# A change to a kernel

A Trainium2 kernel in raw Bass for eight cores. Each change is traced through the code before it is run; then its result is given, and at the end why.

## The inputs

From the reference program:

~~~python
kernel_name = 'mk_macaron_d2_jaxref_r8_62f761'
~~~

The reference program's inputs, by name, type and shape, before any split over the cores:

~~~text
L0_attn_x: float32 [4, 512, 128]
L0_attn_qkv_w: float32 [3072, 128]
L0_attn_out_w: float32 [128, 1024]
L0_attn_bias_p: float32 [16, 1, 1]
L0_attn_bias_a: float32 [16, 1, 1]
L0_attn_rope_freqs: float32 [32]
L0_ffn_gate_w: float32 [32, 128]
L0_ffn_gate_b: float32 [32]
L0_ffn_w1: float32 [32, 129, 512]
L0_ffn_w2: float32 [32, 513, 128]
L1_attn_Wq: float32 [128, 128]
L1_attn_Wk: float32 [128, 128]
L1_attn_Wv: float32 [128, 128]
L1_attn_Wo: float32 [128, 128]
L1_ffn_w_gate: float32 [352, 128]
L1_ffn_w_up: float32 [352, 128]
L1_ffn_w_down: float32 [128, 352]
~~~

## The kernel

This version passes the check below. Parts that the changes do not touch are left out, as marked.

~~~python
import math
from contextlib import ExitStack
import numpy as np
import concourse.bass as bass
from concourse import mybir
F32 = mybir.dt.float32
I32 = mybir.dt.int32
F32R = mybir.dt.float32r
ALU = mybir.AluOpType
ACT = mybir.ActivationFunctionType
AX = mybir.AxisListType
NCORES = 8
P = 128
B, S, D = 4, 512, 128
TB = S // P
TO = TB // 2
SO = TO * P
OWN = ((0, 3), (1, 2))
KEYS = (2 * P, 4 * P)
E, H1 = 32, 512
NJ = 4
NR = E // NJ
NC1 = H1 // P
LN_EPS = 1e-5
I4, BLK = 352, 16
I4P = 384
GR = 88
BIG = 3.0e38
WIN = S + 3 * P
NU = 8
SLOPES = [2.0 ** (-0.5 * (h + 1)) for h in range(16)]
def at(e, sem, value):
    if value <= 0:
        return
    e.wait_ge(sem, value)
class Chain:
    def __init__(self, e, sem):
        self.e, self.sem, self.n = e, sem, 0
    def __call__(self, ins):
        ins.then_inc(self.sem, 1)
        self.n += 1
        self.e.wait_ge(self.sem, self.n)
def build(nc, a, out):
    ctx = ExitStack()
    with ctx:
        def sb(name, shape, dt=F32):
            return ctx.enter_context(nc.sbuf_tensor(name, shape, dt))
        def sem(name):
            return ctx.enter_context(nc.semaphore(name))
# ... lines 50 to 58 left out
        wd = sb("wd", [P, 3, D])
        ident = sb("ident", [P, P])
        wo0 = sb("wo0", [P, 8, D])
        wqkv = sb("wqkv", [P, 8, 3, P])
# ... lines 63 to 71 left out
        CT = gat[:, 2, :].rearrange("p (t m) -> p t m", t=TB)
        scr = sb("scr", [P, 6, 512])
        SS = sb("SS", [P, 2, S])
        qcos = sb("qcos", [P, S])
        RB = sb("RB", [P, TB, P])
# ... lines 77 to 95 left out
        PS = ctx.enter_context(nc.psum_tensor("PS", [P, 8, 512], F32))
        phase1, phase2 = ExitStack(), ExitStack()
        def own(stack, name, shape, dt=F32):
            return stack.enter_context(nc.sbuf_tensor(name, shape, dt))
# ... lines 100 to 115 left out
        QS0, KH0, KL0 = (QS0_even, QS0_odd), (KH0_even, KH0_odd), (KL0_even, KL0_odd)
        EARLY_V = 4
        def V0(n):
            v = W1[:, 16 * WIN + n * S:16 * WIN + (n + 1) * S] if n < EARLY_V else gat[:, 0, :]
            return v.rearrange("p (k m) -> p k m", k=4)
        LOW = (low_bits[:, 0, :], low_bits[:, 1, :])
        COSP = (qcos[:, :], kcs[:, 0, :])
        SINP = (gat[:, 3, :], kcs[:, 1, :])
        HIGH = (scr[:, 5, :], gat[:, 1, :])
        OT = gat[:, 2, :]
        PP = scr[:, 0:4, :]
        RS = scr[:, 4, :]
        phase2.close()
        PT1 = own(phase2, "PT1", [P, 2, 4, 4, SO])
        V1 = own(phase2, "V1", [P, TB, D])
        RB1 = own(phase2, "RB1", [P, TO, P])
        K4 = own(phase2, "K4", [P, 4, S], F32R)
        Q4 = own(phase2, "Q4", [P, 4, SO])
        wo1 = own(phase2, "wo1", [P, 4, D])
        wqk1 = own(phase2, "wqk1", [P, 2, 4, P])
        wv1 = own(phase2, "wv1", [P, D])
        phase2.close()
        phase1.close()
        QP1 = own(phase1, "QP1", [P, 4, 4, SO], F32R)
        SS1 = own(phase1, "SS1", [P, 3, S])
        VS1 = own(phase1, "VS1", [P, 4, 4, 4, 32])
        q_xs, q_m, q_e = (own(phase1, n, [P, 2, 2 * I4]) for n in ("q_xs", "q_m", "q_e"))
        q_sc, q_ri = (own(phase1, n, [P, 2, 2 * I4 // BLK]) for n in ("q_sc", "q_ri"))
        f_sg, f_h = (own(phase1, n, [P, 2, 2, I4]) for n in ("f_sg", "f_h"))
        f_hq = own(phase1, "f_hq", [P, 2, 2, I4P])
        f_hT = own(phase1, "f_hT", [P, 2, 2, 3, P])
        phase1.close()
        s_bar = sem("stage_ended")
        s_dve, s_pool = sem("dve_own"), sem("pool_own")
        s_ldx, s_ldc = sem("x_loaded"), sem("constants_loaded")
        s_ldd, s_ldg = sem("fp4_down_loaded"), [sem(f"fp4_{n}_loaded") for n in ("gate", "up")]
        s_ldb, s_ldq = sem("expert_biases_loaded"), sem("wqkv_loaded")
        s_ldo = sem("wo0_loaded")
        s_w1 = [sem(f"w1_experts{g}_loaded") for g in range(NR)]
        s_w2 = [sem(f"w2_experts{g}_loaded") for g in range(NR)]
        s_ld1 = sem("attn1_weights_loaded")
        s_idt, s_io, s_hmk, s_zer, s_sl1 = (sem("ident_ready"), sem("iotas_ready"), sem("head_mask_ready"), sem("masks_zeroed"),
                                            sem("sel1_ready"))
        s_d1, s_dm = sem("key_minus_query_ready"), sem("causal_tables_ready")
        s_gwz, s_gw = sem("gate_pads_zeroed"), sem("gate_ready")
        s_st, s_ln, s_std, s_xn = sem("stats_ready"), sem("variance_ready"), sem("std_ready"), sem("xn_ready")
        s_tp, s_xT = sem("xT_in_psum"), sem("xT_ready")
        s_lg, s_nm, s_ex, s_C = sem("logits_ready"), sem("logit_max_ready"), sem("logit_exp_ready"), sem("C_ready")
        s_ctp, s_CT, s_mps, s_mT = sem("CT_in_psum"), sem("CT_ready"), sem("merged_in_psum"), sem("merged_ready")
        s_h, s_hg, s_htp, s_hT = sem("hidden_in_psum"), sem("hidden_ready"), sem("hiddenT_in_psum"), sem("hiddenT_ready")
        s_ops, s_o, s_y0 = sem("expert_out_in_psum"), sem("expert_out_ready"), sem("moe_y_in_psum")
        s_log, s_tab = sem("distance_logs_ready"), sem("distance_tables_ready")
        s_wq, s_wtp, s_wcp = sem("fp4_weights_quantised"), sem("fp4_weights_in_psum"), sem("fp4_weights_ready")
        s_trig, s_trg = sem("angles_ready"), sem("trig_ready")
        s_fxt, s_fxT = sem("fp4_xT_in_psum"), sem("fp4_xT_ready")
        s_q1, s_qx, s_qh = sem("h0_scaled"), sem("quantised_x_ready"), [sem(f"quantised_h{p}_ready") for p in range(2)]
        s_ga, s_up, s_sg, s_hm, s_tph, s_hqT, s_dn = (sem("gate_in_psum"), sem("up_in_psum"), sem("silu_ready"), sem("h_ready"), sem("hqT_in_psum"),
                                                sem("hqT_ready"), sem("down_in_psum"))
        s_eps, s_wo1z, s_xTo = sem("eps_ready"), sem("wo1_zeroed"), sem("own_xT_ready")
        s_fin, s_out = sem("out_tiles_ready"), sem("out_stored")
        block = ctx.enter_context(nc.Block())
        def end_stage(e):
            e.drain().then_inc(s_bar, 1)
        def wait_stage(e, k):
            at(e, s_bar, 5 * k)
        def barrier(e, k):
            end_stage(e)
            wait_stage(e, k)
        XN_BEFORE = (0, 4, 8, 12, 16, 20)
        def ln_dve(e, ch, l, src, tiles):
            ln_stats(e, ch, l, src, tiles)
            ln_apply(e, src, range(tiles))
        def ln_stats(e, ch, l, src, tiles):
            for t in range(tiles):
                last = e.bn_stats(st[:, t, :], src[:, t, :])
            last.then_inc(s_st, 1)
            e.wait_ge(s_st, l + 1)
            for t in range(tiles):
                last = e.bn_aggr(mv[:, t, :], st[:, t, :])
            last.then_inc(s_ln, 1)
            e.wait_ge(s_std, l + 1)
            ch(e.reciprocal(rstd[:, 0:tiles], std[:, 0:tiles]))
        def ln_apply(e, src, tiles):
            for t in tiles:
                e.tensor_scalar(xn[:, t, :], src[:, t, :], mv[:, t, 0:1], rstd[:, t:t + 1], ALU.subtract, ALU.mult).then_inc(s_xn, 1)
        def ln_table(e, l):
            e.activation(warm[:, l:l + 1], eps[:, 0:1], ACT.Sqrt)
        def ln_act(e, l, tiles):
            e.wait_ge(s_ln, l + 1)
            e.activation(std[:, 0:tiles], mv[:, 0:tiles, 1], ACT.Sqrt, bias=eps[:, 0:1]).then_inc(s_std, 1)
            e.activation(warm[:, 6 + l:7 + l], eps[:, 0:1], ACT.Silu if l in (3, 5) else ACT.Exp)
            wait_stage(e, l)
        def keep_warm(e, bank, count):
            for _ in range(count):
                e.matmul(PS[:, bank, 0:P], ident[:, :], ident[:, :], start=True, stop=True)
        def xt_pe(e, l, k):
            for t in range(TB):
                e.wait_ge(s_xn, XN_BEFORE[l] + t + 1)
                last = e.transpose(PS[:, 0, t * P:(t + 1) * P], xn[:, t, :], ident[:, :])
            last.then_inc(s_tp, 1)
        def xt_act(e, k):
            e.wait_ge(s_tp, k + 1)
            e.activation(xT[:, :], PS[:, 0, :], ACT.Copy).then_inc(s_xT, 1)
        WARM_LN, WARM_COPY, WARM_TOP8, WARM_QUANT, WARM_H = 8, 4, 14, (22, 14), (18, 10)
        def moe_pe(e, r, k):
            if r == 1:
                keep_warm(e, 2, WARM_LN)
            xt_pe(e, 2 * r, k)
            if r == 0:
                e.wait_ge(s_gw, 1)
            else:
                keep_warm(e, 2, WARM_COPY)
            e.wait_ge(s_xT, k + 1)
            e.matmul(PS[:, 4, :], gwTp[:, :], xT[:, :], start=True, stop=True).then_inc(s_lg, 1)
            if r == 0:
                e.wait_ge(s_ldb, 16)
                e.wait_ge(s_sl1, 1)
            e.matmul(PS[:, 1, :], sel1[:, :], b1p, start=True, stop=False, skip_group_check=True)
            e.matmul(PS[:, 3, 0:D], sel1[:, :], b2p, start=True, stop=False, skip_group_check=True)
            if r == 1:
                keep_warm(e, 2, WARM_TOP8)
            e.wait_ge(s_C, r + 1)
            for t in range(TB):
                last = e.transpose(PS[:, 5, t * P:(t + 1) * P], prob[:, t * P:(t + 1) * P], ident[:, :])
            last.then_inc(s_ctp, 1)
            keep_warm(e, 2, WARM_COPY)
            e.wait_ge(s_CT, r + 1)
            for t in range(TB):
                last = e.matmul(PS[:, 6, 0:P], xn[:, t, :], CT[:, t, :], start=(t == 0), stop=(t == TB - 1))
            last.then_inc(s_mps, 1)
            e.wait_ge(s_mT, r + 1)
            for g in range(NR):
                e.wait_ge(s_w1[g], 16 * (r + 1))
                for j in range(NJ):
                    last = e.matmul(PS[32 * j:32 * j + NR, 1, :], mTm[:, j, NR * g:NR * g + NR], w1_sb[:, NJ * g + j, :],
                                    start=False, stop=(g == NR - 1), skip_group_check=True)
            last.then_inc(s_h, 1)
            e.wait_ge(s_hg, r + 1)
            for c in range(NC1):
                last = e.transpose(PS[:, 2, c * P:(c + 1) * P], hsb[:, c::NC1], ident[:, :])
            last.then_inc(s_htp, 1)
            e.wait_ge(s_hT, r + 1)
            for g in range(NR):
                if r == 0 and g >= NR // 2:
                    keep_warm(e, 7, WARM_COPY)
                e.wait_ge(s_w2[g], 16 * (r + 1))
                for c in range(NC1):
                    for j in range(NJ):
                        last = e.matmul(PS[32 * j:32 * j + NR, 3, 0:D], hTm[:, c, j, NR * g:NR * g + NR],
                                        w2_sb[:, NJ * g + j, c, :], start=False, stop=(g == NR - 1 and c == NC1 - 1),
                                        skip_group_check=True)
            last.then_inc(s_ops, 1)
            e.wait_ge(s_o, r + 1)
            for t in range(TB):
                last = e.matmul(PS[:, 7, t * P:(t + 1) * P], prob[:, t * P:(t + 1) * P], o_sb[:, :], start=True, stop=True,
                                skip_group_check=True)
            last.then_inc(s_y0, 1)
            if r == 1:
                prep_pe(e)
        def moe_act(e, r, k):
            ln_act(e, 2 * r, TB)
            xt_act(e, k)
            e.wait_ge(s_nm, r + 1)
            e.activation(expl, prob, ACT.Exp, bias=col[:, 0:1], accum_out=col[:, 1:2]).then_inc(s_ex, 1)
            e.wait_ge(s_ctp, r + 1)
            e.activation(gat[:, 2, :], PS[:, 5, :], ACT.Copy).then_inc(s_CT, 1)
            if r == 0:
                prep_act(e)
            e.wait_ge(s_h, r + 1)
            e.activation(hsb, PS[:, 1, :], ACT.Gelu).then_inc(s_hg, 1)
            if r == 0:
                e.wait_ge(s_pc, 1)
                e.wait_ge(s_abs, 1)
                for h in range(16):
                    e.activation(T0[:, h, :], dist[:, :], ACT.Ln, bias=1.0, scale=acol[:, h:h + 1]).then_inc(s_log, 1)
            e.wait_ge(s_ops, r + 1)
            e.activation(o_sb[:, :], PS[:, 3, 0:D], ACT.Copy).then_inc(s_o, 1)
            ln_table(e, 2 * r + 1)
            if r == 1:
                prep_copies(e)
        s_pc, s_abs = sem("attn0_bias_scales_ready"), sem("distances_ready")
        def table(e, h):
            e.wait_ge(s_log, h + 1)
            e.tensor_scalar(T0[:, h, :], T0[:, h, :], pcol[:, h:h + 1], None, ALU.mult).then_inc(s_tab, 1)
        def moe_dve(e, ch, r):
            ln_dve(e, ch, 2 * r, x, TB)
            wait_stage(e, 2 * r)
            if r == 0:
                e.wait_ge(s_ldc, 16)
                e.wait_ge(s_gwz, 1)
                e.tensor_copy(gwTp[:, :].rearrange("p (j b) -> p j b", j=NJ)[:, :, 0:NR],
                              gwT.rearrange("p (r j) -> p j r", j=NJ)).then_inc(s_gw, 1)
            else:
                e.memset(wdraw_p[:, I4:], 0.0)
                e.wait_ge(s_ldd, 16)
                weight_scale(e, ch, *down_weight())
# ... lines 312 to 349 left out
        MAGIC = 1.5 * 2.0 ** 22
        def quant_scale(e, ch, src, sc, ri):
            ch(e.tensor_reduce(sc, src, AX.X, ALU.max, apply_absolute_value=True))
            ch(e.tensor_scalar(sc, sc, 1.0 / 6.0, 1e-12, ALU.mult, ALU.max))
            ch(e.reciprocal(ri, sc))
        def quant_magic(e, ch, src, ri, xs, ex, m):
            ch(e.scalar_tensor_tensor(xs, src, 1.0 - 2.0 ** -22, ri, ALU.mult, ALU.mult))
            ch(e.tensor_scalar(ex, xs.bitcast(I32), 0x7F800000, None, ALU.bitwise_and))
            return e.tensor_scalar(m, ex.bitcast(F32), 1.0, MAGIC, ALU.max, ALU.mult)
        def bc(sc, nb):
            return sc.unsqueeze(2).broadcast_to([sc.shape[0], nb, BLK])
        def blocks(v):
            return v.rearrange("p (n k) -> p n k", k=BLK)
        def weight_operands(rows, nb):
            n = nb * BLK
            return q8_sc[0:rows, 0:nb], q8_ri[0:rows, 0:nb], q8_xs[0:rows, 0:n], q8_e[0:rows, 0:n], q8_m[0:rows, 0:n]
        def weight_scale(e, ch, w, rows, nb):
            sc, ri, xs, ex, m = weight_operands(rows, nb)
            quant_scale(e, ch, blocks(w), sc, ri)
            ch(quant_magic(e, ch, blocks(w), bc(ri, nb), blocks(xs), blocks(ex.bitcast(I32)), blocks(m)))
        def weight_round(e, ch, w, rows, nb):
            sc, ri, xs, ex, m = weight_operands(rows, nb)
            ch(e.tensor_tensor(xs, xs, m, ALU.add))
            ch(e.tensor_tensor(xs, xs, m, ALU.subtract))
            e.tensor_tensor(blocks(w), blocks(xs), bc(sc, nb), ALU.mult).then_inc(s_wq, 1)
        def gate_up(half):
            return wraw[0:GR, 4 * half:4 * half + 4, :].rearrange("p j d -> p (j d)"), GR, 4 * D // BLK
        def down_weight():
            return wdraw, P, I4 // BLK
# ... lines 379 to 384 left out
        UT = (TB // 2, TO // 2)
        def q_operands(r, kind, p):
            nt = UT[r]
            if kind == "x":
                src = dst = blocks(xn[:, nt * p:nt * p + nt, :].rearrange("p t d -> p (t d)"))
                n = nt * D
            else:
                src = blocks(f_h[:, p, 0:nt, :].rearrange("p t i -> p (t i)"))
                dst = f_hq[:, p, 0:nt, 0:I4].rearrange("p t (n k) -> p t n k", k=BLK)
                n = nt * I4
            return src, dst, [v[:, p, 0:n] for v in (q_xs, q_e, q_m)], [v[:, p, 0:n // BLK] for v in (q_sc, q_ri)]
# ... lines 396 to 408 left out
        def banks(r, p, first):
            return slice(first, first + 2) if UT[r] == 2 else slice(first + p, first + p + 1)
        def h_tile(r, p, k):
            return TB * r + UT[r] * p + k
        def h_parts(r, p, k):
            return r + 1 if p == 0 else UT[0] * r + k + 1
        def fp4_pe(e, r):
            nt = UT[r]
            def gate_up(p):
# ... lines 418 to 420 left out
                for k in range(nt):
                    last = e.transpose(PS[:, 0, k * P:(k + 1) * P], xn[:, nt * p + k, :], ident[:, :])
                last.then_inc(s_fxt, 1)
                if p == 0:
                    keep_warm(e, 6, WARM_COPY - 1)
                e.wait_ge(s_fxT, n + 1)
                at(e, s_hm, n if nt == 2 else 2 * r)
                for bank, half, sem in ((2, 0, s_ga), (4, I4, s_up)):
                    for k in range(nt):
                        t = nt * p + k
                        last = e.matmul(PS[:, banks(r, p, bank).start + k, 0:I4], xT[:, t * P:(t + 1) * P], wgu[:, half:half + I4],
                                        start=True, stop=True)
                    last.then_inc(sem, 1)
            def down(p):
                for k in range(nt):
                    i = h_tile(r, p, k)
                    e.wait_ge(s_qh[p], h_parts(r, p, k))
                    at(e, s_hqT, i - 1 if nt == 2 else TB)
                    for c in range(3):
                        last = e.transpose(PS[:, banks(r, p, 6).start + k, c * P:(c + 1) * P], f_hq[:, p, k, c * P:(c + 1) * P],
                                           ident[:, :])
                    last.then_inc(s_tph, 1)
                keep_warm(e, 1 - p, 2)
                for k in range(nt):
                    e.wait_ge(s_hqT, h_tile(r, p, k) + 1)
                    for c in range(3):
                        last = e.matmul(PS[:, 1 - p, k * D:(k + 1) * D], f_hT[:, p, k, c, :], wd[:, c, :],
                                        start=(c == 0), stop=(c == 2), skip_group_check=True)
                last.then_inc(s_dn, 1)
            keep_warm(e, 6, WARM_QUANT[r])
            for p in range(2):
                gate_up(p)
            keep_warm(e, 6, WARM_H[r])
            for p in range(2):
                down(p)
        def fp4_act(e, r, l):
            nt = UT[r]
            ln_act(e, l, 2 * nt)
            for p in range(2):
                n = 2 * r + p
                e.wait_ge(s_fxt, n + 1)
                e.activation(xT[:, nt * p * P:nt * (p + 1) * P], PS[:, 0, 0:nt * P], ACT.Copy).then_inc(s_fxT, 1)
                e.wait_ge(s_ga, n + 1)
                e.activation(f_sg[:, p, 0:nt, :], PS[:, banks(r, p, 2), 0:I4], ACT.Silu).then_inc(s_sg, 1)
            for p in range(2):
                for k in range(nt):
                    e.wait_ge(s_tph, h_tile(r, p, k) + 1)
                    e.activation(f_hT[:, p, k, :, :].rearrange("p c m -> p (c m)"), PS[:, banks(r, p, 6).start + k, 0:I4P], ACT.Copy)\
                        .then_inc(s_hqT, 1)
            if r == 0:
                ln_table(e, 4)
        def fp4_dve(e, ch, r, l, src_x):
            nt = UT[r]
            def scale(kind, p):
                src, dst, (xs, ex, mm), (sc, ri) = q_operands(r, kind, p)
                quant_scale(e, ch, src, sc, ri)
                return quant_magic(e, ch, src, bc(ri, sc.shape[-1]), blocks(xs), blocks(ex.bitcast(I32)), blocks(mm))
            ln_stats(e, ch, l, src_x, 2 * nt)
            wait_stage(e, l)
            if r == 0:
                e.memset(f_hq[:, :, :, I4:I4P], 0.0)
            for p in range(2):
                ln_apply(e, src_x, range(nt * p, nt * p + nt))
                e.wait_ge(s_xn, XN_BEFORE[l] + nt * (p + 1))
                ch(scale("x", p))
                quant_round(e, ch, r, "x", p)
            for p in range(2):
                n = 2 * r + p
                e.wait_ge(s_sg, n + 1)
                e.wait_ge(s_up, n + 1)
                e.tensor_tensor(f_h[:, p, 0:nt, :], f_sg[:, p, 0:nt, :], PS[:, banks(r, p, 4), 0:I4], ALU.mult).then_inc(s_hm, 1)
                e.wait_ge(s_hm, n + 1)
                if p == 0:
                    scale("h", p).then_inc(s_q1, 1)
                else:
                    ch(scale("h", p))
                    quant_round(e, ch, r, "h", p)
            for p in range(2):
                e.wait_ge(s_dn, 2 * r + p + 1)
                xv = src_x[:, nt * p:nt * p + nt, :].rearrange("p t d -> p (t d)")
                last = e.scalar_tensor_tensor(xv, PS[:, 1 - p, 0:nt * D], 0.5, xv, ALU.mult, ALU.add)
                if r == 0:
                    ch(last)
                else:
                    last.then_inc(s_fin, 1)
        def fp4_pool(e, ch, r):
            e.wait_ge(s_q1, r + 1)
            quant_round(e, ch, r, "h", 0)
        BOTH = ("scores_in_psum", "scores_ready", "exp_ready", "recip_ready", "recip_spread", "probsT_in_psum",
                "probsT_ready", "rsum_in_psum", "rsum_ready", "v_ready", "out_in_psum", "outT_ready", "y_in_psum")
        ONLY = (("q_in_psum", "k_in_psum", "v_in_psum", "q_rotated", "k_rotated", "q_ready", "k_ready", "q_high", "k_high",
                 "q_low", "k_low", "q_stacked", "k_stacked", "first_q0_masked", "first_q1_masked"),
                ("q_in_psum", "k_in_psum", "v_in_psum", "all_v_ready", "q_high", "k_high", "q_low", "k_low", "q_masked",
                 "probsT_ready_dve"))
        QK = ("q", "k")
        STACKED = (4 * 16, 8 * 16)
        names = {(w, n): sem(f"a{w}_{n}") for w in (0, 1) for n in BOTH + ONLY[w]}
        def g_(w, n):
            return names[(w, n)]
        HB = (2, 4)
        NB = (8, 4)
        QT = (TB, TO)
        def width(w, u):
            return S if w == 0 else KEYS[u % TO]
        def v_bank(n):
            return (2, 3, 6, 7)[n] if n < EARLY_V else 4
        PV_AT, RSUMS_AT, RSUMS_COPY_AT, OUT_AT, Y_AT = (3, 4, 5, 6), 5, 6, 0, 2
        T_LAG, EVAC_LAG = 1, 2
        PT = ((PT0_even, PT0_odd), (PT1[:, 0], PT1[:, 1]))
        LAST = tuple((((0, n // 2, 6), (n // 2, n, 4))) for n in (S, SO))
        RBW = (RB, RB1)
        DVE_EVAC = ((), (1, 5))
        def qk1_bank(n, k):
            if k == 0:
                half = (0, 0, SO, SO)[n]
                return PS[:, (5, 6, 6, 5)[n], half:half + SO]
            return PS[:, (4, 2, 4, 7)[n], :]
        def score_bank(w, U):
            return U % 2 if w == 0 or U < NU else (0, 1, 4)[U % 3]
        def wait_evac(e, w, U):
            if U < 0:
                return
            n, u = divmod(U, NU)
            late = DVE_EVAC[w]
            if u in late:
                e.wait_ge(g_(w, "probsT_ready_dve"), n * len(late) + late.index(u) + 1)
            else:
                e.wait_ge(g_(w, "probsT_ready"), n * (NU - len(late)) + sum(v not in late for v in range(u + 1)))
        def evac(e, w, n, u):
            e.wait_ge(g_(w, "probsT_in_psum"), n * NU + u + 1)
            at(e, g_(w, "out_in_psum"), n - 1)
            h, qt = u // QT[w], u % QT[w]
            nk = width(w, u) // P
            dst = PT[w][n % 2][:, h, 0:nk, qt * P:(qt + 1) * P]
            src = PS[:, 2 + u % 2, 0:nk * P].rearrange("p (k m) -> p k m", k=nk)
            if u in DVE_EVAC[w]:
                e.tensor_copy(dst, src).then_inc(g_(w, "probsT_ready_dve"), 1)
            else:
                e.activation(dst, src, ACT.Copy).then_inc(g_(w, "probsT_ready"), 1)
        def wait_stacked(e, k, n):
            at(e, g_(0, QK[k] + "_stacked"), n * STACKED[k])
        K_FIRST = PT0_odd[:, 0, 0, :]
        def q_first(h):
            return PT0_odd[:, 0, 1 + h, :]
        def att_pe(e, w):
            def scores(n, u):
                U = n * NU + u
                bank = score_bank(w, U)
                if w == 1 and U == NU:
                    e.wait_ge(g_(1, "k_low"), 3)
                else:
                    at(e, g_(w, "scores_ready"), U - 1 if w == 0 or U < NU else U - 2)
                h, qt = u // QT[w], u % QT[w]
                q0 = qt * P
                if w == 0 and n == 0:
                    if u == 0:
                        e.wait_ge(g_(0, "k_ready"), 1)
                    if qt == 0:
                        e.wait_ge(g_(0, ("first_q0_masked", "first_q1_masked")[h]), 1)
                    last = e.matmul(PS[:, bank, :], q_first(h)[:, q0:q0 + P], K_FIRST, start=True, stop=True)
                elif w == 0:
                    if u == 0:
                        for k in range(2):
                            wait_stacked(e, k, n)
                    lhs = QS0[n % 2][:, h, q0:q0 + P]
                    e.matmul(PS[:, bank, :], lhs, KH0[n % 2][:, h, :], start=True, stop=False)
                    last = e.matmul(PS[:, bank, :], lhs, KL0[n % 2][:, h, :], start=False, stop=True)
                else:
                    if n == 0 or u == 0:
                        e.wait_ge(g_(1, "q_masked"), h + 1 if n == 0 else 4 + n)
                    wd_ = width(1, u)
                    last = e.matmul(PS[:, bank, 0:wd_], QP1[:, n, h, q0:q0 + P], K4[:, n, 0:wd_], start=True, stop=True)
                last.then_inc(g_(w, "scores_in_psum"), 1)
            def proj(n, k):
                if k == 0:
                    at(e, g_(0, "v_ready"), n - 2)
                else:
                    at(e, g_(0, "rsum_ready"), n - 3)
                at(e, g_(0, QK[k] + "_rotated"), n)
                e.matmul(PS[:, 4 + k, :], wqkv[:, n, k, :], xT[:, :], start=True, stop=True).then_inc(g_(0, QK[k] + "_in_psum"), 1)
            def v_proj(n):
                if n >= EARLY_V:
                    e.wait_ge(g_(0, "q_rotated"), min(n + 3, NB[0]))
                for t in range(TB):
                    last = e.matmul(PS[:, v_bank(n), t * P:(t + 1) * P], xT[:, t * P:(t + 1) * P], wqkv[:, n, 2, :], start=True, stop=True,
                                    skip_group_check=True)
                last.then_inc(g_(0, "v_in_psum"), 1)
            def proj1(n, k):
                if (n, k) in ((2, 1), (3, 0)):
                    e.wait_ge(g_(1, QK[k] + "_low"), 1)
                rhs = (xTo, xT)[k]
                e.matmul(qk1_bank(n, k), wqk1[:, k, n, :], rhs[:, :], start=True, stop=True)\
                    .then_inc(g_(1, QK[k] + "_in_psum"), 1)
            def probs_t(n, u):
                U = n * NU + u
                e.wait_ge(g_(w, "exp_ready"), U + 1)
                wait_evac(e, w, U - 2)
                for k in range(width(w, u) // P):
                    last = e.transpose(PS[:, 2 + u % 2, k * P:(k + 1) * P], PP[:, u % 4, k * P:(k + 1) * P], ident[:, :])
                last.then_inc(g_(w, "probsT_in_psum"), 1)
            def pv(n, k):
                if k == 0:
                    wait_evac(e, w, (n + 1) * NU - 1)
                    if DVE_EVAC[w]:
                        wait_evac(e, w, n * NU + DVE_EVAC[w][-1])
                    e.wait_ge(g_(w, "v_ready"), n + 1)
                    at(e, g_(w, "outT_ready"), n)
                    if (w, n) == (1, 0):
                        e.wait_ge(g_(1, "q_low"), 3)
                M = P // HB[w]
                q0, q1 = (0, S) if w == 0 else (0 if k * P < KEYS[0] else P, SO)
                for h in range(HB[w]):
                    lhs = V0(n)[:, k, M * h:M * h + M] if w == 0 else VS1[:, n, k, h, :]
                    last = e.matmul(PS[M * h:M * h + M, 6, q0:q1], lhs, PT[w][n % 2][:, h, k, q0:q1],
                                    start=(k == 0), stop=(k == 3), skip_group_check=True)
                if k == 3:
                    last.then_inc(g_(w, "out_in_psum"), 1)
            def rsums(n):
                e.wait_ge(g_(w, "recip_spread"), n + 1)
                at(e, g_(w, "rsum_ready"), n)
                if w == 0:
                    e.wait_ge(g_(0, "k_rotated"), min(n + 4, NB[0]))
                else:
                    e.wait_ge(g_(1, "q_low"), 4)
                for t in range(QT[w]):
                    last = e.transpose(PS[:, 5, t * P:(t + 1) * P], RBW[w][:, t, :], ident[:, :])
                last.then_inc(g_(w, "rsum_in_psum"), 1)
            def y(n):
                e.wait_ge(g_(w, "outT_ready"), n + 1)
                if (w, n) == (1, 0):
                    e.wait_ge(g_(1, "k_low"), 4)
                y_tiles(n, range(QT[w]))
            def y_tiles(n, tiles):
                rhs = wo1[:, n, :] if w == 1 else wo0[:, n, :]
                for t in tiles:
                    last = e.matmul(PS[:, 7, t * P:(t + 1) * P], OT[:, t * P:(t + 1) * P], rhs,
                                    start=(n == 0 and t == 0), stop=(n == NB[w] - 1), skip_group_check=True)
                last.then_inc(g_(w, "y_in_psum"), 1)
            N = NB[w]
            if w == 0:
                keep_warm(e, 7, 10)
                xt_pe(e, 1, 1)
                keep_warm(e, 7, WARM_COPY)
                e.wait_ge(s_ldq, 16)
                e.wait_ge(s_xT, 2)
                proj(0, 1)
                proj(0, 0)
                v_proj(0)
                v_proj(1)
                proj(1, 1)
                v_proj(2)
                v_proj(3)
                proj(1, 0)
            else:
                keep_warm(e, 7, WARM_LN)
                xt_pe(e, 4, 3)
                keep_warm(e, 7, WARM_COPY)
                e.wait_ge(s_ld1, 16 * 6)
                e.wait_ge(s_xT, 4)
                proj1(0, 1)
                e.wait_ge(s_xTo, 1)
                proj1(0, 0)
                proj1(1, 1)
                proj1(1, 0)
                proj1(2, 0)
                for t in range(TB):
                    last = e.matmul(PS[:, 3, t * P:(t + 1) * P], xT[:, t * P:(t + 1) * P], wv1[:, :], start=True, stop=True,
                                    skip_group_check=True)
                last.then_inc(g_(1, "v_in_psum"), 1)
                proj1(3, 1)
            scores(0, 0)
            scores(0, 1)
            done = 2
            if w == 0:
                e.wait_ge(g_(0, "v_ready"), EARLY_V)
                e.wait_ge(s_ldo, 16)
            else:
                proj1(2, 1)
                proj1(3, 0)
                e.wait_ge(g_(1, "k_low"), 2)
                e.wait_ge(g_(1, "all_v_ready"), 1)
            for n in range(N):
                for u in range(NU):
                    ahead = n * NU + u + (3 if w == 1 and n * NU + u >= NU - 2 else 2)
                    while done <= min(ahead, N * NU - 1):
                        scores(done // NU, done % NU)
                        done += 1
                    if w == 0:
                        if u in (0, 2) and n + 2 < N:
                            proj(n + 2, 1 if u == 0 else 0)
                        if u == 7 and n >= EARLY_V:
                            v_proj(n)
                    if n >= 1 and u in PV_AT:
                        pv(n - 1, PV_AT.index(u))
                    if n >= 1 and u == RSUMS_AT:
                        rsums(n - 1)
                    if n >= 2 and u == Y_AT:
                        y(n - 2)
                    if u >= T_LAG:
                        probs_t(n, u - T_LAG)
                    elif n >= 1:
                        probs_t(n - 1, NU + u - T_LAG)
            for u in range(NU - T_LAG, NU):
                probs_t(N - 1, u)
            y(N - 2)
            for i, (q0, q1, bank) in enumerate(LAST[w]):
                for u in (max(v for v in range(NU) if v % QT[w] < q1 // P), *DVE_EVAC[w]):
                    wait_evac(e, w, (N - 1) * NU + u)
                e.wait_ge(g_(w, "v_ready"), N)
                e.wait_ge(g_(w, "outT_ready"), N - 1)
                M = P // HB[w]
                nk = TB if w == 0 else KEYS[i] // P
                for k in range(nk):
                    for h in range(HB[w]):
                        lhs = V0(N - 1)[:, k, M * h:M * h + M] if w == 0 else VS1[:, N - 1, k, h, :]
                        last = e.matmul(PS[M * h:M * h + M, bank, 0:q1 - q0], lhs, PT[w][(N - 1) % 2][:, h, k, q0:q1],
                                        start=(k == 0), stop=(k == nk - 1), skip_group_check=True)
                last.then_inc(g_(w, "out_in_psum"), 1)
                if i == 0:
                    rsums(N - 1)
            for i, (q0, q1, bank) in enumerate(LAST[w]):
                e.wait_ge(g_(w, "outT_ready"), N + i)
                y_tiles(N - 1, range(q0 // P, q1 // P))
        SCALED = (2, 3)
        def scaled_buffer(w):
            return lambda U: (SS, SS1)[w][:, U % SCALED[w], :]
        def att_act(e, w):
            N = NB[w]
            scaled = scaled_buffer(w)
            def exps(n, u):
                U = n * NU + u
                e.wait_ge(g_(w, "scores_ready"), U + 1)
                at(e, g_(w, "probsT_in_psum"), U - 3)
                wd_ = width(w, u)
                e.activation(PP[:, u % 4, 0:wd_], scaled(U)[:, 0:wd_], ACT.Exp, bias=nmax[:, u % 4:u % 4 + 1],
                             scale=-1.0, accum_out=sums[:, u % 4:u % 4 + 1]).then_inc(g_(w, "exp_ready"), 1)
            def rsums(n):
                e.wait_ge(g_(w, "rsum_in_psum"), n + 1)
                at(e, g_(w, "outT_ready"), n)
                e.activation(RS[:, 0:QT[w] * P], PS[:, 5, 0:QT[w] * P], ACT.Copy).then_inc(g_(w, "rsum_ready"), 1)
            def v_copy(n):
                if n > EARLY_V:
                    e.wait_ge(g_(0, "out_in_psum"), n)
                e.wait_ge(g_(0, "v_in_psum"), n + 1)
                e.activation(V0(n).rearrange("p k m -> p (k m)"), PS[:, v_bank(n), :], ACT.Copy).then_inc(g_(0, "v_ready"), 1)
            def high(n, k):
                e.wait_ge(g_(0, QK[k] + "_ready"), n + 1)
                wait_stacked(e, k, n - 1)
                if k == 1:
                    at(e, g_(0, "scores_in_psum"), (n - 1) * NU)
                e.activation(HIGH[k].bitcast(F32R), COSP[k], ACT.Copy).then_inc(g_(0, QK[k] + "_high"), 1)
            def high1(n, k):
                e.wait_ge(g_(1, QK[k] + "_in_psum"), (1, 3, 3, 4)[n] if k == 0 else (1, 2, 4, 4)[n])
                if k == 0:
                    if n == 2:
                        e.wait_ge(g_(1, "q_low"), 2)
                    e.activation(Q4[:, n, :].bitcast(F32R), qk1_bank(n, 0), ACT.Copy, scale=qscale[:, n:n + 1])\
                        .then_inc(g_(1, "q_high"), 1)
                else:
                    e.activation(K4[:, n, :], qk1_bank(n, 1), ACT.Copy).then_inc(g_(1, "k_high"), 1)
            if w == 0:
                xt_act(e, 1)
                v_copy(0)
                v_copy(1)
                e.wait_ge(g_(0, "q_ready"), 1)
                e.activation(q_first(1), COSP[0], ACT.Copy, scale=parity[:, 1:2]).then_inc(g_(0, "first_q1_masked"), 1)
                v_copy(2)
                v_copy(3)
                high(1, 1)
            else:
                xt_act(e, 3)
                for n, k in ((0, 1), (0, 0), (1, 1)):
                    high1(n, k)
                e.wait_ge(g_(1, "v_in_psum"), 1)
                e.activation(V1[:, :, :].rearrange("p t m -> p (t m)"), PS[:, 3, :], ACT.Copy).then_inc(g_(1, "all_v_ready"), 1)
                high1(1, 0)
            for n in range(N):
                for u in range(NU):
                    exps(n, u)
                    m, v = divmod(n * NU + u - EVAC_LAG, NU)
                    if m >= 0 and v not in DVE_EVAC[w]:
                        evac(e, w, m, v)
                    if w == 1 and n == 0 and u in (1, 2, 4, 5):
                        high1(2 + u // 4, (u - 1) % 3)
                    if u == RSUMS_COPY_AT and n >= 1:
                        rsums(n - 1)
                    if w == 0:
                        if u == 0 and n > EARLY_V:
                            v_copy(n - 1)
                        for m, k in {0: {2: ((1, 0),), 5: ((2, 1),)}, 1: {0: ((2, 0),), 5: ((3, 1),), 7: ((3, 0),)}}\
                                .get(n, {5: ((n + 2, 1),), 7: ((n + 2, 0),)}).get(u, ()):
                            if m < N:
                                high(m, k)
            for u in range(NU - EVAC_LAG, NU):
                evac(e, w, N - 1, u)
                if w == 0 and u == NU - 2:
                    v_copy(N - 1)
            rsums(N - 1)
        def add(e, n, k):
            e.wait_ge(g_(0, QK[k] + "_rotated"), n + 1)
            e.tensor_tensor(K_FIRST if (n, k) == (0, 1) else COSP[k], COSP[k], SINP[k], ALU.add).then_inc(g_(0, QK[k] + "_ready"), 1)
        def low(e, n, k):
            e.wait_ge(g_(0, QK[k] + "_high"), n)
            wait_stacked(e, k, n - 1)
            e.tensor_tensor(LOW[k], COSP[k], HIGH[k], ALU.subtract).then_inc(g_(0, QK[k] + "_low"), 1)
        def att_dve(e, ch, w):
            N = NB[w]
            ns = SCALED[w]
            scaled = scaled_buffer(w)
            def recip(n, u):
                e.reciprocal(rsum[:, n % 2, u:u + 1], sums[:, u % 4:u % 4 + 1]).then_inc(g_(w, "recip_ready"), 1)
            def step(n, u):
                U = n * NU + u
# ... lines 834 to 849 left out
            def out_t(n):
                e.wait_ge(g_(w, "out_in_psum"), n + 1)
                e.wait_ge(g_(w, "rsum_ready"), n + 1)
                at(e, g_(w, "y_in_psum"), n)
                wd_ = QT[w] * P
                e.tensor_tensor(OT[:, 0:wd_], PS[:, 6, 0:wd_], RS[:, 0:wd_], ALU.mult).then_inc(g_(w, "outT_ready"), 1)
            def rope(n, k, part):
                if part == 0:
                    e.wait_ge(g_(0, QK[k] + "_in_psum"), n + 1)
                    if (n, k) == (1, 0):
                        e.wait_ge(g_(0, "first_q1_masked"), 1)
                    at(e, g_(0, QK[k] + "_low"), n - 1)
                    e.tensor_tensor(COSP[k], PS[:, 4 + k, :], cosT[:, :], ALU.mult)
                elif part == 1:
                    e.tensor_tensor(SINP[k][0:64, :], PS[64:128, 4 + k, :], sinT[64:128, :], ALU.mult)
                else:
                    e.tensor_tensor(SINP[k][64:128, :], PS[0:64, 4 + k, :], sinT[0:64, :], ALU.mult)\
                        .then_inc(g_(0, QK[k] + "_rotated"), 1)
            def low1(n, k):
                e.wait_ge(g_(1, QK[k] + "_high"), n + 1)
                if k == 1:
                    e.tensor_tensor(K4[64:128, n, :], qk1_bank(n, 1)[64:128, :], K4[64:128, n, :].bitcast(F32), ALU.subtract)\
                        .then_inc(g_(1, "k_low"), 1)
                else:
                    for r0 in (32, 96):
                        last = e.scalar_tensor_tensor(Q4[r0:r0 + 32, n, :], qk1_bank(n, 0)[r0:r0 + 32, :], qscale[r0:r0 + 32, n:n + 1],
                                                      Q4[r0:r0 + 32, n, :], ALU.mult, ALU.subtract)
                    last.then_inc(g_(1, "q_low"), 1)
            def mask_first():
                e.wait_ge(g_(1, "q_low"), 1)
                for h in range(4):
                    e.tensor_scalar(QP1[:, 0, h, :], Q4[:, 0, :], hmask4[:, h:h + 1], None, ALU.mult).then_inc(g_(1, "q_masked"), 1)
# ... lines 882 to 903 left out
            for n in range(N):
                for u in range(NU):
                    step(n, u)
                    if w == 0:
                        if n == 0 and u < 2:
                            for part in ((0,), (1, 2))[u]:
                                rope(1, 0, part)
# ... lines 911 to 914 left out
                    if w == 1:
                        split = {0: (1, 1), 1: (1, 0), 2: (2, 0), 3: (2, 1), 5: (3, 0), 6: (3, 1)}
                        if n == 0 and u in split:
                            low1(*split[u])
                    m, v = divmod(n * NU + u - ns, NU)
                    if m >= 0 and v in DVE_EVAC[w]:
                        evac(e, w, m, v)
                    if u == OUT_AT and n >= 2:
                        out_t(n - 2)
            for v in DVE_EVAC[w]:
# ... lines 925 to 929 left out
            out_t(N - 2)
            for i, (q0, q1, bank) in enumerate(LAST[w]):
                e.wait_ge(g_(w, "out_in_psum"), N + i)
                e.wait_ge(g_(w, "rsum_ready"), N)
                e.wait_ge(g_(w, "y_in_psum"), N - 1)
                e.tensor_tensor(OT[:, q0:q1], PS[:, bank, 0:q1 - q0], RS[:, q0:q1], ALU.mult).then_inc(g_(w, "outT_ready"), 1)
            if w == 1:
                ch(e.tensor_scalar(xo[:, :, :], x[:, 1:3, :], mine[:, 1:2], None, ALU.mult))
# ... lines 938 to 942 left out
        def att_pool(e, ch, w):
            N = NB[w]
            def spread(n):
                e.wait_ge(g_(w, "recip_ready"), (n + 1) * NU)
                at(e, g_(w, "rsum_in_psum"), n)
                shape = [P, QT[w], HB[w], P // HB[w]]
                e.tensor_tensor(RBW[w][:, :, :].rearrange("p t (h m) -> p t h m", h=HB[w]),
                                rsum[:, n % 2, 0:NU].rearrange("p (h t) -> p t h", t=QT[w]).unsqueeze(3).broadcast_to(shape),
                                one[:, 0:1].unsqueeze(2).unsqueeze(3).broadcast_to(shape), ALU.mult).then_inc(g_(w, "recip_spread"), 1)
            def masks(n):
                e.wait_ge(g_(1, "q_low"), n + 1)
                shape = [P, 4, SO]
                e.tensor_tensor(QP1[:, n, :, :], Q4[:, n, :].unsqueeze(1).broadcast_to(shape),
                                hmask4[:, :].unsqueeze(2).broadcast_to(shape), ALU.mult).then_inc(g_(1, "q_masked"), 1)
# ... lines 957 to 979 left out
        def stacks(e, n, k, part):
            src = (HIGH[k], LOW[k])[part]
            e.wait_ge(g_(0, QK[k] + ("_high", "_low")[part]), n)
            for h in range(2):
                if k == 0:
                    p0 = 64 * part
                    e.dma_start(QS0[n % 2][p0:p0 + 64, h, :].bitcast(F32), src[h::2, :]).then_inc(g_(0, "q_stacked"), 16)
                else:
                    dst = (KH0, KL0)[part][n % 2]
                    for c in (0, 64):
                        e.dma_start(dst[c:c + 64, h, :].bitcast(F32), src[h::2, :]).then_inc(g_(0, "k_stacked"), 16)
        def att0_sp(e):
            done = 0
            for n in range(1, NB[0]):
# ... lines 994 to 996 left out
                heads = 2 * (n - 2)
                while done < NR - 2 and (done + 1) * NJ * H1 <= heads * WIN:
                    e.wait_ge(g_(0, "scores_ready"), heads * TB)
                    w1_load(e, done)
# ... lines 1001 to 1029 left out
        def fp4_load(e, half):
            e.dma_start(wraw[0:GR, 4 * half:4 * half + 4, :], a["wgu"][half].rearrange("(j p) d -> p j d", p=GR)).then_inc(s_ldg[half], 16)
        def w1_load(e, g):
            n = NJ * H1
            e.dma_start(W1[:, n * g:n * (g + 1)], a["w1"][g]).then_inc(s_w1[g], 16)
        def w2_load(e, g):
            n = NJ * NC1 * D
            e.dma_start(W2[:, n * g:n * (g + 1)], a["w2"][g]).then_inc(s_w2[g], 16)
        def consts_pool(e, ch):
            ch(e.memset(ident[:, :], 0.0))
            e.affine_select(out=ident[:, :], in_=ident[:, :], compare_op=ALU.not_equal, fill=1.0, base=0,
                            pattern=[[-1, P]], channel_multiplier=1).then_inc(s_idt, 1)
            e.memset(mTm[:, :, :], 0.0).then_inc(s_zer, 1)
# ... lines 1043 to 1045 left out
            e.tensor_copy(sel1[:, :].rearrange("p (j b) -> p j b", j=NJ)[:, :, 0:NR],
                          ident[0:E, 0:E].rearrange("p (r j) -> p j r", j=NJ)).then_inc(s_sl1, 1)
            e.iota(cosT[:, :], [[1, S]], base=0, channel_multiplier=0, allow_small_or_imprecise_dtypes=True).then_inc(s_io, 1)
            ch(e.iota(dist[:, :], [[1, WIN]], base=-3 * P, channel_multiplier=-1, allow_small_or_imprecise_dtypes=True))
            for c in range(2):
                e.affine_select(out=d1[:, c, :], in_=dist[:, c * WIN // 2:(c + 1) * WIN // 2], compare_op=ALU.is_ge, fill=-1e30,
# ... lines 1052 to 1058 left out
        TWO_PI = 2.0 * math.pi
# ... lines 1060 to 1062 left out
        RND = 1.5 * 2.0 ** 23
        def prep_tables(e, ch):
# ... lines 1065 to 1083 left out
            for h in range(2):
                ch(e.tensor_reduce(parity[:, h:h + 1], ident[:, h::2], AX.X, ALU.add))
            e.wait_ge(s_d1, 2)
            def window(start, w):
                cut = WIN // 2
                if start < cut < start + w:
                    return [(0, cut - start, d1[:, 0, start:cut]), (cut - start, w, d1[:, 1, 0:start + w - cut])]
                c = start // cut
                return [(0, w, d1[:, c, start - c * cut:start - c * cut + w])]
# ... lines 1093 to 1102 left out
        def prep_copies(e):
            for i, (bank, dst) in enumerate(((6, wd[:, :, :].rearrange("p c m -> p (c m)")), (2, wgu[:, I4:]), (1, wgu[:, 0:I4]))):
                e.wait_ge(s_wtp, i + 1)
                e.activation(dst, PS[:, bank, 0:dst.shape[-1]], ACT.Copy).then_inc(s_wcp, 1)
        def prep_act(e):
            e.wait_ge(s_d1, 2)
            e.activation(dist[:, :], dist[:, :], ACT.Abs).then_inc(s_abs, 1)
            e.wait_ge(s_trig, 1)
            e.activation(cosT[:, :], scr[:, 0, :], ACT.Sin).then_inc(s_trg, 1)
            e.activation(sinT[:, :], scr[:, 2, :], ACT.Sin).then_inc(s_trg, 1)
        def prep_pe(e):
            e.wait_ge(s_wq, 1)
            for c in range(3):
                last = e.transpose(PS[:, 6, c * P:(c + 1) * P], wdraw_p[:, c * P:(c + 1) * P], ident[:, :])
            last.then_inc(s_wtp, 1)
            for half, bank in ((1, 2), (0, 1)):
                e.wait_ge(s_wq, 3 - half)
                for j in range(4):
                    last = e.transpose(PS[:, bank, j * GR:(j + 1) * GR], wraw[0:GR, 4 * half + j, :], ident[0:GR, 0:GR])
                last.then_inc(s_wtp, 1)
        @block.sync
# ... lines 1124 to 1214 left out
def kernel(**inputs):
# ... lines 1216 to 1224 left out
    wqk1 = _np.stack([_np.tile(t[w].reshape(D, 4, 1, 32), (1, 1, 4, 1)).reshape(D, 4, P) for w in ("L1_attn_Wq", "L1_attn_Wk")])
# ... lines 1226 to 1238 left out
    cst = _np.concatenate([
        t["L0_ffn_gate_w"].T, _np.zeros((P, 2), _np.float32),
        _np.tile(t["L0_attn_bias_a"].reshape(1, 16), (P, 1)), _np.tile(t["L0_attn_bias_p"].reshape(1, 16), (P, 1)),
        qscale, _np.tile(_np.repeat(t["L0_attn_rope_freqs"], 2), 2).reshape(P, 1), gate_b.reshape(P, 1)], axis=1)
# ... lines 1243 to 1249 left out
    aps = {k[3:]: nc.dram_tensor(k, v.shape, _mybir.dt.from_np(v.dtype), kind="ExternalInput").ap() for k, v in maps[0].items()}
    out = nc.dram_tensor("out", (TO, P, D), F32, kind="ExternalOutput").ap()
# ... lines 1252 to 1259 left out
~~~

## The check

Each version is built for the chip and then run in the instruction-level simulator with its race detector on. The run must end, and the outputs must be finite and agree with the reference within bounds. A version can fail by a data race, a semaphore race, a deadlock, NaN or inf, wrong values, a read of memory that it has not written, or a refusal by the build. The simulator fills memory that was never written with NaN and refuses most reads of bytes that still belong to an earlier tile.

## Change 1, to the kernel above

~~~diff
--- before.py
+++ after.py
@@ -216,7 +216,7 @@
         def xt_act(e, k):
             e.wait_ge(s_tp, k + 1)
             e.activation(xT[:, :], PS[:, 0, :], ACT.Copy).then_inc(s_xT, 1)
-        WARM_LN, WARM_COPY, WARM_TOP8, WARM_QUANT, WARM_H = 8, 4, 14, (22, 14), (18, 10)
+        WARM_LN, WARM_COPY, WARM_TOP8, WARM_QUANT, WARM_H, WARM_STEP = 8, 4, 14, (22, 14), (28, 10), 3
         def moe_pe(e, r, k):
             if r == 1:
                 keep_warm(e, 2, WARM_LN)
@@ -524,7 +524,7 @@
             return S if w == 0 else KEYS[u % TO]
         def v_bank(n):
             return (2, 3, 6, 7)[n] if n < EARLY_V else 4
-        PV_AT, RSUMS_AT, RSUMS_COPY_AT, OUT_AT, Y_AT = (3, 4, 5, 6), 5, 6, 0, 2
+        PV_AT, RSUMS_AT, RSUMS_COPY_AT, OUT_AT, Y_AT = (3, 3, 6, 6), 5, 6, 0, 2
         T_LAG, EVAC_LAG = 1, 2
         PT = ((PT0_even, PT0_odd), (PT1[:, 0], PT1[:, 1]))
         LAST = tuple((((0, n // 2, 6), (n // 2, n, 4))) for n in (S, SO))
@@ -613,8 +613,10 @@
                     .then_inc(g_(1, QK[k] + "_in_psum"), 1)
             def probs_t(n, u):
                 U = n * NU + u
+                wait_evac(e, w, U - 2)
+                if w == 1 and n == 0:
+                    keep_warm(e, 2 + u % 2, WARM_STEP)
                 e.wait_ge(g_(w, "exp_ready"), U + 1)
-                wait_evac(e, w, U - 2)
                 for k in range(width(w, u) // P):
                     last = e.transpose(PS[:, 2 + u % 2, k * P:(k + 1) * P], PP[:, u % 4, k * P:(k + 1) * P], ident[:, :])
                 last.then_inc(g_(w, "probsT_in_psum"), 1)
@@ -710,8 +712,9 @@
                             proj(n + 2, 1 if u == 0 else 0)
                         if u == 7 and n >= EARLY_V:
                             v_proj(n)
-                    if n >= 1 and u in PV_AT:
-                        pv(n - 1, PV_AT.index(u))
+                    for k in range(4):
+                        if n >= 1 and u == PV_AT[k]:
+                            pv(n - 1, k)
                     if n >= 1 and u == RSUMS_AT:
                         rsums(n - 1)
                     if n >= 2 and u == Y_AT:
~~~

### Trace

1. The diff, hunk by hunk.
 - Hunk 1: `WARM_H[0]` goes from 18 to 28, and the name `WARM_STEP = 3` is added. It touches `keep_warm(e, 6, WARM_H[r])`, PSUM bank 6.
 - Hunk 2: `PV_AT` becomes `(3, 3, 6, 6)`. It touches the PE issue points of `pv` (bank 6) in both attentions.
 - Hunk 3: in `probs_t`, `wait_evac` precedes the `exp_ready` wait. For w = 1, n = 0, three `keep_warm` matmuls go into bank `2 + u % 2`, columns 0:128, between the two waits.
 - Hunk 4: `PV_AT.index(u)` becomes a loop over k = 0..3.

2. Hunk 1. Six names meet six values. The 28 matmuls follow both `gate_up` calls, and `keep_warm(e, 6, WARM_QUANT[r])` already wrote bank 6 in that stage. In r = 0, gate uses banks 2 and 3 and up uses 4 and 5. `down` writes bank 6 only afterwards, on the same engine. Only the count grows, with no new reader between. Part of `gate_up` is left out; nothing here depends on it.

3. Hunk 4. With `index(u)`, two equal entries would have returned the first k only. The new loop gives u = 3: k = 0, 1 and u = 6: k = 2, 3. Every k is issued once per n, ascending. The nested functions have their own k, and the tail loop rebinds it, so the loop variable does no harm.

4. Hunk 2: are `pv`'s operands ready when k = 1 goes earlier? The k = 0 call, still at u = 3, waits `wait_evac(e, w, (n + 1) * NU - 1)`, the last DVE evacuation, `v_ready` and `outT_ready`. For w = 1, n = 1 in the loop, pv(0, 0) waits for evacuation U = 7 (ACT count 6) and U = 5 (DVE count 2), so all that `pv` reads of PT1[:, 0] is written. k = 1 follows directly and inherits those waits.

5. Can k = 2, moved later to u = 6, lose an operand? PT half (n-1)%2 is rewritten by evac of n+1, which waits `out_in_psum` >= n. That count comes from pv(n-1, 3), after k = 2 on PE. `v_copy` also waits `out_in_psum`. Closed.

6. Is the open accumulation in bank 6 disturbed between u = 3 and u = 6? The Trainium skill's PSUM page says a start clears the bits of the whole bank on its quadrants. Between come scores (banks 0, 1, 4), transposes (2, 3) and `rsums` (5); `proj` is at u = 0 and 2, and `y` at u = 2 uses bank 7. None starts a group in bank 6. At w = 1, n = 1, pv k = 0 also waits `q_low` 3, which covers projections (1,0) and (2,0) from bank 6.

7. Hunk 3, first trips: who still reads banks 2 and 3 at U = 0 and 1, where `wait_evac` returns at once? Bank 2 held projection (1,1), read by ACT `high1(1, 1)` and DVE `low1(1, 1)`. Bank 3 held the v projection, read by the ACT copy into V1. Before the loop PE waits `k_low` 2 and `all_v_ready` 1. The second `k_low` is `low1(1, 1)`, which itself waits `k_high` 2, the second K copy. So both readers are finished before the first warm matmul.

8. Later trips. u = 2: evac(0) on ACT, `probsT_ready` 1. u = 3: evac(1) on DVE, `probsT_ready_dve` 1. u = 7, issued at n = 1, u = 0: evac(5), dve count 2. Each is the only prior reader of that bank, so moving the wait above the warm matmuls is what protects them from a bank conflict. Other projections of n = 0 sit in banks 4 to 7.

9. Do the warm products leak into the transposes? Both are TensorE instructions, whose PSUM writes the skill states land in issue order. Transposes of U and U-2 already reuse these columns with no clear between but their own, and `evac` waits for `probsT_in_psum`, incremented only by the last transpose. For width 256 or 512, columns 0:128 are always rewritten by the k = 0 transpose.

10. Could the swapped waits deadlock? ACT runs `exps(U)` before evac(U-2). `exps(U)` needs `scores_ready` U+1 and `probsT_in_psum` U-3. scores(U) was issued at least two steps earlier on PE, and the transposes of U-3 precede too. Both PE waits were already required before the same transposes, so no edge is new. `step` is partly left out, but its position is unchanged.

11. Weighing: no fault remains. The riskiest access is the first warm matmul in bank 2 at U = 0, closed by `e.wait_ge(g_(1, "k_low"), 2)`, with bank 3 closed by `all_v_ready`. The forecast is a pass.

Verdict before the run: it passes the check (chance of passing: 93 in 100).

### Result

The version passed the check. It also gave the right result on a Trainium2 chip.

## Why change 1 passed

A near version failed with a data race:

~~~text
PsumBankConflict: PSUM bank conflict (core 0): Activation READ(PS) and the earlier PE WRITE(PS) both use PSUM bank 2, partitions 0-31, and nothing orders them: the earlier instruction is PE instruction #1142 and engine Activation is only synchronized with PE instructions through #1138.
Prior Instruction I-2709 :  PE Matmult out=[dt.float32@PS_set+1408:[[4096, 128], [1, 128]]] in=[dt.float32@ident_set:[[128, 128], [1, 128]], dt.float32@ident_set:[[128, 128], [1, 128]]] start_tensor_calc=True stop_tensor_calc=True tile_size=(128, 128) tile_position=(0, 0) 
[cut]
~~~

From that version to this one:

~~~diff
--- before.py
+++ after.py
@@ -206,7 +206,7 @@
             e.activation(warm[:, 6 + l:7 + l], eps[:, 0:1], ACT.Silu if l in (3, 5) else ACT.Exp)
             wait_stage(e, l)
-        def keep_warm(e, bank, count, at_col=0):
+        def keep_warm(e, bank, count):
             for _ in range(count):
-                e.matmul(PS[:, bank, at_col:at_col + P], ident[:, :], ident[:, :], start=True, stop=True)
+                e.matmul(PS[:, bank, 0:P], ident[:, :], ident[:, :], start=True, stop=True)
         def xt_pe(e, l, k):
             for t in range(TB):
@@ -614,6 +614,8 @@
             def probs_t(n, u):
                 U = n * NU + u
+                wait_evac(e, w, U - 2)
+                if w == 1 and n == 0:
+                    keep_warm(e, 2 + u % 2, WARM_STEP)
                 e.wait_ge(g_(w, "exp_ready"), U + 1)
-                wait_evac(e, w, U - 2)
                 for k in range(width(w, u) // P):
                     last = e.transpose(PS[:, 2 + u % 2, k * P:(k + 1) * P], PP[:, u % 4, k * P:(k + 1) * P], ident[:, :])
@@ -718,6 +720,4 @@
                     if n >= 2 and u == Y_AT:
                         y(n - 2)
-                    if w == 1 and n == 0:
-                        keep_warm(e, 2, WARM_STEP, at_col=3 * P)
                     if u >= T_LAG:
                         probs_t(n, u - T_LAG)
~~~

The riskiest addition is the `keep_warm` in `probs_t`, a PE write into the bank that `evac` reads. `wait_evac(e, w, U - 2)` now stands above it. At U = 2 it waits for `probsT_ready` 1, so ACT has finished evac(0) from bank 2. At U = 3 it waits for `probsT_ready_dve` 1, so DVE has finished evac(1) from bank 3. The first two trips are covered before the loop by `k_low` 2 and `all_v_ready` 1.

The near version called `keep_warm(e, 2, WARM_STEP, at_col=3 * P)` in the loop, ahead of `probs_t` and without an evac wait. The printed write is `PS_set+1408`, which is 2 * 512 + 384: bank 2, the unused-looking last 128 columns. At u = 2 it follows the transposes of U = 0, whose increment lets ACT read bank 2. The message says ACT is synchronized only through PE #1138, while the write is #1142. The read is cut off; evac(0) is the likely one.

The deciding rule is the PSUM page's: two engines on one bank and quadrant collide even at disjoint columns. The message reports at that grain too. The near version on a chip: not run.

The trace in hindsight. Step 8 decided it: the wait above the warm matmuls protects the bank. One phrase there is false, "Each is the only prior reader of that bank": before U = 7, bank 3 had been read by the V copy, evac(1), evac(3) and evac(5), and evac(5) is the latest. The earlier ones are ordered by `all_v_ready` and the waits at U = 3 and U = 5, so the conclusion stands.

Step 7 takes `low1(1, 1)` as the second `k_low`; the first is in left-out lines. Step 9's "with no clear between" is a guess, since the printed `transpose` call shows no accumulate flag. The result settles that no warm product remained in the values. Step 10 leaned on the partly printed `step`; the run ended, which settles that doubt.

To carry over. When filler matmuls are added to a PSUM bank that another engine drains, check that the wait for the last drain precedes the first filler. Choosing columns the reader does not use is no protection, because the conflict goes by bank and quadrant.
